# A change to a kernel

A Trainium2 kernel in raw Bass. Each change is traced through the code before it is run; then its result is given, and at the end why.

## The inputs

From the reference program:

~~~python
kernel_name = 'mk_perceiver_d1_seqx_r2_9c17eb'
~~~

The reference program's inputs, by name, type and shape:

~~~text
x: float32 [4, 128, 512]
ctx_1024: float32 [4, 2048, 512]
fside_1x1xSxS2_0: float32 [1, 1, 128, 2048]
L0_xattn_Wq: float32 [512, 512]
L0_xattn_Wk: float32 [512, 512]
L0_xattn_Wv: float32 [512, 512]
L0_xattn_Wo: float32 [512, 512]
L0_attn_lower_bound: float32 [512]
L0_attn_attn_norm_w: float32 [512]
L0_attn_w_i: float32 [512, 512]
L0_attn_w_f: float32 [512, 512]
L0_attn_w_g: float32 [512, 512]
L0_attn_g_norm_w: float32 [512]
L0_attn_w_o: float32 [512, 512]
L0_attn_mlp_norm_w: float32 [512]
L0_attn_w_gate: float32 [2816, 512]
L0_attn_w_down: float32 [512, 1408]
L0_ffn_Wr: float32 [512, 8]
L0_ffn_br: float32 [8]
L0_ffn_W1: float32 [8, 512, 2048]
L0_ffn_b1: float32 [8, 2048]
L0_ffn_W2: float32 [8, 2048, 512]
L0_ffn_b2: float32 [8, 512]
~~~

## The kernel

This version passes the check below. Parts that the changes do not touch are left out, as marked.

~~~python
from contextlib import ExitStack
import concourse.bass as bass
from concourse import mybir
F32 = mybir.dt.float32
F32R = mybir.dt.float32r
BF16 = mybir.dt.bfloat16
I32 = mybir.dt.int32
U32 = mybir.dt.uint32
ALU = mybir.AluOpType
ACT = mybir.ActivationFunctionType
AX = mybir.AxisListType
P = 128
B = 4
D = 512
DT = D // P
KEYS = 2048
HEADS = 16
DH = D // HEADS
QUAD = P // DH
QUADS = B * DT
# ... lines 21 to 25 left out
CHUNKS = KEYS // CHUNK
BANK = 512
EXPERTS = 8
HID = 2048
HT = HID // P
STACKS = 4
WIDTHS = (192, 176, 160, 128, 128, 128, 128, 128)
SLOTS = max(WIDTHS)
# ... lines 34 to 36 left out
COLS = {"i": DT * D, "f": DT * D, "g": DT * D, "o": DT * D, "gate": DT * 2 * INNER, "down": IT * D}
FIRST = {mat: sum(COLS[m] for m in MATS[:i]) for i, mat in enumerate(MATS)}
# ... lines 39 to 51 left out
    def __init__(self, sem, keys, by=1):
        self.sem, self.by, self.turn = sem, by, 0
        self.keys = [key if isinstance(key, tuple) else (key,) for key in keys]
        self.value = {key: (i + 1) * by for i, key in enumerate(self.keys)}
    def at(self, *key):
        return self.sem, self.value[key]
    def made(self, *key):
        assert self.keys[self.turn] == key, (self.keys[self.turn], key)
        self.turn += 1
        return self.sem, self.by
class Steps:
    def __init__(self, sem):
        self.sem, self.count = sem, 0
    def made(self):
        self.count += 1
        return self.sem, 1
    def last(self):
        return self.sem, self.count
class Ring:
    def __init__(self, banks, first=0):
        self.banks, self.turn, self.of = banks, first, {}
        self.freed = {w: None for w in banks}
    def take(self, use, freed):
        w = self.banks[self.turn % len(self.banks)]
        self.turn += 1
        return w, self.hold(w, use, freed)
    def restart(self):
        self.turn = 0
    def hold(self, w, use, freed):
        before, self.freed[w], self.of[use] = self.freed[w], freed, w
        return before
# ... lines 83 to 86 left out
        self.first = {mat: min(p for p, (m, _) in enumerate(self.pieces) if m == mat) for mat in mats}
# ... lines 88 to 96 left out
def perceiver_block(nc, a, out):
    with ExitStack() as life:
        def sb(name, shape, dt, stack=life):
            return stack.enter_context(nc.sbuf_tensor(name, shape, dt))
        def sem(name):
            return life.enter_context(nc.semaphore(name))
        def events(name, keys, by=1):
            return Events(sem(name), list(keys), by)
        psum = life.enter_context(nc.psum_tensor("psum", [P, 8, BANK], F32))
        ident = sb("ident", [P, P], F32)
# ... lines 107 to 109 left out
        x1 = sb("x1", [P, B, D], F32)
# ... lines 111 to 161 left out
        rows = lambda w: w.rearrange("(k p) n -> p k n", p=P)
# ... lines 163 to 183 left out
        def quarter(j, at=0):
            first = (j + at) % QUAD * DH
# ... lines 186 to 271 left out
        def projected_tiles(b):
            order = [("keys", c, m) for c in range(CHUNKS) for m in range(DT if c < CHUNKS - 1 else DT - 1)]
# ... lines 274 to 284 left out
        def tensor_attention(pe):
            def project_key_tile(b, c, m, ks=range(DT)):
                number, half = CHUNKS * b + c, c % 2
                if ks[0] == 0:
                    w, free = work.take(("keys", b, c, m), keys_copied.at(b, c, m))
# ... lines 290 to 301 left out
            def project_value_tile(b, kt, ks=range(DT)):
                half, t = kt // VTILES % 2, kt % VTILES
                if ks[0] == 0:
                    w, free = work.take(("values", b, kt), values_copied(b, kt))
# ... lines 306 to 317 left out
            def join_sums(b):
                window = WINDOWS[b]
                columns = len(window.sums)
                w, free = work.take(("mean", b), mean_ready.at(b))
# ... lines 322 to 325 left out
            def project_queries():
                for t in range(B):
                    w, free = work.take(("x", t), x_copied.at(t))
# ... lines 329 to 335 left out
                for g in range(DT):
                    w, free = work.take(("q", g), q_scaled.at(g))
# ... lines 338 to 345 left out
            def score(n, j, c):
# ... lines 347 to 350 left out
                w, free = scores.take((n, j, c), biased.at(n, j, c))
# ... lines 352 to 389 left out
            def turn_sums(n):
                w, free = (scores.take(("sums", n), sums_copied.at(n)) if n < QUADS - 1 else
# ... lines 392 to 462 left out
        def vector_attention(dve):
# ... lines 464 to 558 left out
            def ternary_step(b, tile):
                window = WINDOWS[b]
                if window.sum_at <= tile < window.sum_at + len(window.sums):
                    column = tile - window.sum_at
                    mat, part = window.sums[column]
                    width = COLS[mat] // window.parts
                    lo = (window.first[mat] + 1) * window.size + part * width
# ... lines 566 to 780 left out
        def sync_attention(sp):
# ... lines 782 to 801 left out
            def load_stack(n, j):
                place = stack_place(n, j)
# ... lines 804 to 814 left out
            def ternary_step(b, tile):
                window = WINDOWS[b]
                if tile == window.load_at:
                    sp.wait_ge(*turned.at(DT * b - 1, LAST))
                    for mat in window.mats:
                        source = rows(a[f"w_{mat}_t"])
                        lo = (window.first[mat] + 1) * window.size
# ... lines 822 to 824 left out
                for half, store_at in window.stores:
                    if tile == store_at:
                        count, size = len(window.pieces) // 2, window.size
                        first = half * count
                        lo = FIRST[window.mats[0]] + first * size
# ... lines 830 to 882 left out
        GATE_AT, STACKED = (16, 8, 0), 24
# ... lines 884 to 906 left out
        b1_all = sb("b1_all", [P, EXPERTS, HT], F32, region_2)
        b2_raw = sb("b2_raw", [STACKED, D], F32, region_2)
        b2_stack = sb("b2_stack", [STACKED, D], F32R, region_2)
        gate_stack = sb("gate_stack", [P, B, STACKED], F32R, region_2)
        iota_e = sb("iota_e", [P, EXPERTS], F32, region_2)
        later_e = sb("later_e", [P, EXPERTS], F32, region_2)
        allowed = sb("allowed", [P, EXPERTS], F32, region_2)
        iota_s = sb("iota_s", [P, SLOTS], F32, region_2)
        token = sb("token", [P, B * EXPERTS], F32, region_2)
        token_halves = sb("token_halves", [P, 2, B], F32, region_2)
        token_parts = sb("token_parts", [P, B, 2], BF16, region_2)
        before = sb("before", [P, P], BF16, region_2)
# ... lines 919 to 926 left out
        GROUPS = ((0, BANK), (BANK, BANK), (2 * BANK, INNER - 2 * BANK))
        SHARED = 1
        z_tiles = tuple(range(k0, min(k0 + QUAD, IT)) for k0 in range(0, IT, QUAD))
        Z_BY_VECTOR = 1
        ROW = D + 4
# ... lines 932 to 938 left out
        xm = sb("xm", [P, B, ROW], F32)
# ... lines 940 to 943 left out
        tokens = range(B)
# ... lines 945 to 994 left out
        last = QUADS - 1
# ... lines 996 to 1005 left out
        def tensor_recurrence(pe, turn_pair, multiply_pair, turn_sums, add_attention, add_attention_early):
            def take(use, *freed):
                w, free = eight.take(use, freed)
                if free is None:
                    ring = scores if w in scores.banks else work
                    free = (ring.freed[w] if w in ring.banks else weighted.at(last),)
                for one in free:
                    pe.wait_ge(*one)
                return w
# ... lines 1015 to 1054 left out
            def multiply_up(b, i):
                lo, count = GROUPS[i]
# ... lines 1057 to 1203 left out
        def vector_recurrence(dve, move_pair, spread_sums, copy_sums, finish, add_attention):
# ... lines 1205 to 1268 left out
            def swish_up(b, i):
                lo, count = GROUPS[i]
                part = z[:, b, lo:lo + count]
                dve.wait_ge(*up_sigmoid.at(b, i))
                dve.scalar_tensor_tensor(part, psum[:, eight.of["gate", b, i], 0:count], tok[:, 2, b:b + 1], part,
                                         ALU.mult, ALU.mult).then_inc(*up_swished.made(b, i))
            def gate_up(b, i):
                lo, count = GROUPS[i]
# ... lines 1277 to 1425 left out
        def scalar_recurrence(act, raise_head, move_pair):
# ... lines 1427 to 1467 left out
            def sigmoid_up(b, i):
                lo, count = GROUPS[i]
# ... lines 1470 to 1490 left out
            def copy_x2(b):
                act.wait_ge(*x2_turned.at(b))
                act.copy(xmT[:, :, tokens_of(b)],
                         psum[:, eight.of["x", b], :].rearrange("p (k t) -> p k t", k=DT)).then_inc(
# ... lines 1495 to 1604 left out
        def gpsimd_recurrence(pool):
            own = gpsimd_own
            def root(key, b, eps, width=D):
# ... lines 1608 to 1610 left out
                pool.tensor_scalar(dst, dst, 1.0 / width, eps, ALU.mult, ALU.add).then_inc(*own.made())
# ... lines 1612 to 1626 left out
            def least_centred(b):
                pool.wait_ge(*row_measured.at(1, b))
                pool.tensor_scalar(scalars("centred")[:, b:b + 1], meanvar[:, b, 1:2], 1e-6 * (1.0 + 1e-6),
                                   1e-6 * 1e-6 * 1e-5, ALU.mult, ALU.add).then_inc(*own.made())
            def least(key, b):
                dst = scalars(key)[:, b:b + 1]
                pool.wait_ge(*squared.at(key, b))
                pool.tensor_scalar(dst, dst, 1e-6 / D, 1e-6 * 1e-6, ALU.mult, ALU.add).then_inc(*own.made())
            def spread_rows(layer, b, rstd):
                pool.wait_ge(*row_measured.at(layer, b))
                pool.tensor_scalar(rstd, meanvar[:, b, 1:2], 1.0, 1e-5, ALU.mult, ALU.add).then_inc(*own.made())
# ... lines 1638 to 1655 left out
            def spread_quantum(b):
                pool.wait_ge(*quantum_ready.at("a", b))
                pool.tensor_copy(spread[:, b, :], scalars("a_quantum")[:, b:b + 1].broadcast_to([P, P])).then_inc(
# ... lines 1659 to 1678 left out
            def join_residual(b):
                pool.wait_ge(*o_added.at(b))
                pool.tensor_tensor(x1[:, b, :], x1[:, b, :], resid[:, b, :], ALU.add).then_inc(*x1_joined.made(b))
            def gate_up(b):
                lo, count = GROUPS[SHARED]
# ... lines 1684 to 1687 left out
            def split_b2():
                pool.wait_ge(*route_in.at("b2", GATE_AT[-1]))
                pool.tensor_copy(b2_stack[:, :], b2_raw[:, :]).then_inc(*own.made())
# ... lines 1691 to 1793 left out
        def sync_recurrence(sp, store_quad):
            lo, hi = FIRST["gate"], FIRST["down"]
            sp.wait_ge(*keys_projected.at(B - 1, CHUNKS - 1, DT - 1))
            sp.wait_ge(*ternary_stored.at(B - 1, 1))
            sp.dma_start(ternary[:, 0:lo], ternary_dram[:, 0:lo]).then_inc(*ternary_in.made("recurrence"))
            sp.wait_ge(*scored.at(last, QUAD - 1, UNITS - 1))
            sp.wait_ge(*attended_stored.at(QUADS - DT - 1))
            sp.dma_start(wo_sb[:, :, :], rows(a["wo"])).then_inc(*attended_in.made("wo"))
# ... lines 1802 to 1804 left out
            for n, key in enumerate(("attn_norm", "g_norm", "mlp_norm")):
                sp.dma_start(gains[:, n, :], a[key].rearrange("(o d) -> o d", o=1).broadcast_to([P, D])).then_inc(
# ... lines 1807 to 1809 left out
            sp.dma_start(ternary[:, lo:hi], ternary_dram[:, lo:hi]).then_inc(*wq_in.made("gate"))
# ... lines 1811 to 1818 left out
            sp.dma_start(br[:, :], a["br"].rearrange("(o e) -> o e", o=1).broadcast_to([P, EXPERTS])).then_inc(
                *route_in.made("br"))
            sp.dma_start(b1_all[:, :, :], a["b1_t"]).then_inc(*route_in.made("b1"))
            for at in GATE_AT:
                sp.dma_start(b2_raw[at:at + EXPERTS, :], a["b2"]).then_inc(*route_in.made("b2", at))
            for b in tokens:
                sp.wait_ge(*row_normed.at(2, b))
                sp.dma_start(xm_dram[b * P:(b + 1) * P, 0:D], xm[:, b, 0:D]).then_inc(*rows_out.made(b))
        h_high = sb("h_high", [P, HT, P], F32R)
        xg = sb("xg", [P, 2, 2, ROW], F32)
        xT = sb("xT", [P, 2, DT, SLOTS], F32)
# ... lines 1830 to 1835 left out
        b1 = sb("b1", [P, EXPERTS, HT], F32)
        b1_at = sb("b1_at", [P, EXPERTS, HT, EXPERTS], F32)
        apart = sb("apart", [P, B, 2], F32)
        onehot = sb("onehot", [P, 2 * B, EXPERTS], F32)
        gate = sb("gate", [P, B, EXPERTS], F32)
        gate_second = sb("gate_second", [P, B, EXPERTS], F32)
        gateT = sb("gateT", [STACKED, B * P], F32R)
        chosen = sb("chosen", [P, B, EXPERTS], BF16)
        keys_e = sb("keys_e", [P, EXPERTS], F32)
        ranked = sb("ranked", [P, EXPERTS], F32)
        order = sb("order", [P, EXPERTS], U32)
        order_f = sb("order_f", [P, EXPERTS], F32)
        over = sb("over", [P, EXPERTS], F32)
        load = sb("load", [P, 1], I32)
        same = sb("same", [P, EXPERTS, EXPERTS], F32)
        place = sb("place", [P, B, EXPERTS], F32)
        place_in = sb("place_in", [P, B, EXPERTS], F32)
# ... lines 1853 to 1858 stand in the diff
        out_rows = out.rearrange("b s d -> (b s) d")
        JOBS = [(r, 0, width) for r, width in enumerate(WIDTHS)]
        MAIN = len(JOBS)
        for r, width in enumerate(WIDTHS):
            JOBS += [(r, lo, min(P, B * P - lo)) for lo in range(width, B * P, P)]
        def tiles_of(q):
            width = JOBS[q][2]
# ... lines 1866 to 1873 stand in the diff
        each = range(len(JOBS))
        with_tiles = [(q, st) for q in each for st, _ in tiles_of(q)]
        wides = [q for q in each if wide(q)]
        pieces = [(q, i) for q in each for i in range(PIECES)]
        weights_in = [events(f"piece{i}_in", pieces[i::PLACES], 16) for i in range(PLACES)]
        narrows = [q for q in each if not wide(q)]
        HALVES_OF = [(j, s) for j in range(DT) for s in range(2)]
        high_made, low_made = (events(name, [(q, *half) for q in narrows for half in HALVES_OF])
                               for name in ("high_made", "low_made"))
        h_high_made, h_low_made = (events(name, [(q, g) for q in narrows for g in range(DT)])
                                   for name in ("h_high_made", "h_low_made"))
# ... lines 1885 to 1893 stand in the diff
        hidden_a = events("hidden_a", [(q, h) for q in each for h in range(1, HT, 2)])
        w2_used = events("w2_used", [(q, j) for q in each for j in range(DT - 1)])
        y_done = events("y_done", [(q, k) for q in each for k in range(DT if wide(q) else 1)])
        yT_v = events("yT_v", [(q, k) for q in wides for k in range(0, DT, 2)])
        yT_a = events("yT_a", [(q, k) for q in wides for k in range(1, DT, 2)])
        y_turned = events("y_turned", [(q, st) for q in wides for st, _ in tiles_of(q)])
# ... lines 1900 to 1908 stand in the diff
            return weights_in[place_of(q, i)].at(q, i)
        def rows_of(s):
            return slice(2 * s, 2 * s + 2)
        def last_tile(q):
            return tiles_of(q)[-1][0]
        def hidden_ready(q, h):
            return (hidden_a if h % 2 else hidden_v).at(q, h)
        def y_place(q, k):
            return psum[:, y_banks.of[q, k], 0:JOBS[q][2]]
        def tensor_experts(pe):
            pe.wait_ge(*routed_v.at("chosen"))
# ... lines 1920 to 1931 left out
            mm.then_inc(*routed_t.made("places"))
            def find_rows(q):
                w, free = spare_banks.take(("ids", q), ids_ready.at(q))
                pe.wait_ge(*picks.at(q))
                if free:
                    pe.wait_ge(*free)
                for st, count in tiles_of(q):
                    for b in tokens:
                        mm = pe.matmul(psum[0:count, w, 2 * st:2 * st + 2], pick[:, b, st * P:st * P + count],
                                       token_parts[:, b, :], start=(b == 0), stop=(b == B - 1))
                mm.then_inc(*ids_done.made(q))
            def turn_rows(q):
                for st, count in tiles_of(q):
                    w, free = spare_banks.take(("rows", q, st), rows_ready_v.at(q) if st else rows_ready_a.at(q))
                    if st == 0:
                        pe.wait_ge(*gathered.at(q, last_tile(q)))
                    if free:
                        pe.wait_ge(*free)
                    for k in range(DT):
                        mm = pe.transpose(psum[:, w, k * P:k * P + count], xg[0:count, q % 2, st, k * P:(k + 1) * P],
                                          ident[0:count, 0:count])
                    mm.then_inc(*rows_turned.made(q, st))
            def hidden_tile(q, h):
                width, piece = JOBS[q][2], place_of(q, h // 4)
# ... lines 1956 to 1962 stand in the diff
                if free:
                    pe.wait_ge(*free)
                for k in range(DT):
                    mm = pe.matmul(psum[:, w, 0:width], wring[piece][:, k, h % 4 * P:(h % 4 + 1) * P],
                                   xT[:, q % 2, k, 0:width], start=(k == 0), stop=(k == DT - 1))
                mm.then_inc(*hidden_done.made(q, h))
            def output_wide(q):
                width = JOBS[q][2]
                for k in range(DT):
                    _, free = y_banks.take((q, k), (yT_a if k % 2 else yT_v).at(q, k))
                    pe.wait_ge(*free)
# ... lines 1974 to 1984 left out
            def output_narrow(q):
                width = JOBS[q][2]
                w, free = y_banks.take((q, 0), y_ready_a.at(q))
                pe.wait_ge(*free)
                for h in range(HT):
# ... lines 1990 to 1997 left out
                    mm = pe.matmul(psum[0:width, w, :], h_low[:, h, 0:width], high, start=False, stop=(h == HT - 1))
                    if h % 4 == 3 and h < HT - 1:
                        mm.then_inc(*w2_used.made(q, h // 4))
                mm.then_inc(*y_done.made(q, 0))
            def turn_output(q):
                pe.wait_ge(*yT_v.at(q, DT - 2))
                pe.wait_ge(*yT_a.at(q, DT - 1))
                for st, count in tiles_of(q):
                    w, free = spare_banks.take(("y", q, st), y_ready_v.at(q) if st else y_ready_a.at(q))
                    pe.wait_ge(*free)
                    for k in range(DT):
# ... lines 2009 to 2014 stand in the diff
                    turn_rows(first)
                for q in range(first, end):
# ... lines 2017 to 2024 stand in the diff
                    if wide(q):
# ... lines 2026 to 2044 stand in the diff
                with pe.If_cmp(fullest, 0, "IS_GT"):
                    jobs(MAIN, len(JOBS))
        def vector_experts(dve):
            own = vector_own
            dve.wait_ge(*constants.at("router"))
            dve.wait_ge(*own.last())
            dve.tensor_tensor(apart[:, :, 0], best[:, :, 1], best[:, :, 0],
                              ALU.subtract).then_inc(*routed_v.made("apart"))
            dve.tensor_copy(xm[:, :, D:D + 2], best_at[:, :, 0:2]).then_inc(*own.made())
            dve.wait_ge(*own.last())
            for i in range(2):
                marked = dve.tensor_tensor(
                    onehot[:, i * B:(i + 1) * B, :],
                    iota_e[:, :].rearrange("p (o e) -> p o e", o=1).broadcast_to([P, B, EXPERTS]),
                    xm[:, :, D + i:D + i + 1].broadcast_to([P, B, EXPERTS]), ALU.is_equal)
            marked.then_inc(*own.made())
            dve.wait_ge(*own.last())
            dve.tensor_tensor(chosen[:, :, :], onehot[:, 0:B, :], onehot[:, B:2 * B, :],
                              ALU.add).then_inc(*routed_v.made("chosen"))
            dve.wait_ge(*routed_a.at("second"))
            dve.tensor_scalar(apart[:, :, 0], apart[:, :, 1], 1.0, None, ALU.add).then_inc(*own.made())
            dve.wait_ge(*own.last())
            dve.reciprocal(xm[:, :, D + 2], apart[:, :, 0]).then_inc(*own.made())
            dve.wait_ge(*own.last())
# ... lines 2069 to 2107 stand in the diff
                    marked = dve.tensor_scalar(pick[:, b, 0:width], iota_s[:, 0:width], float(lo),
                                               place_r[:, b, r:r + 1], ALU.add, ALU.is_equal)
                marked.then_inc(*picks.made(q))
            def copy_ids(q):
                w = spare_banks.of["ids", q]
                if q >= IDS:
                    dve.wait_ge(*scattered.at(q - IDS, last_tile(q - IDS)))
                dve.wait_ge(*ids_done.at(q))
                for st, count in tiles_of(q):
                    summed = dve.tensor_scalar(row_id[0:count, q % IDS, st:st + 1], psum[0:count, w, 2 * st:2 * st + 1],
# ... lines 2118 to 2124 stand in the diff
                                    psum[:, spare_banks.of["rows", q, st], :].rearrange("p (k t) -> p k t", k=DT)
                                    [:, :, 0:count]).then_inc(*rows_ready_v.made(q))
            def gate_slots(q):
                r = JOBS[q][0]
                dve.wait_ge(*gathered.at(q, last_tile(q)))
                for st, count in tiles_of(q):
                    for i in range(2):
                        part = dve.scalar_tensor_tensor(
                            slot_gate[0:count, q % 2, st, i:i + 1], xg[0:count, q % 2, st, D + i:D + i + 1],
                            order_f[0:count, r:r + 1], xg[0:count, q % 2, st, D + 2 + i:D + 3 + i], ALU.is_equal,
                            ALU.mult)
                part.then_inc(*own.made())
                dve.wait_ge(*own.last())
                for st, count in tiles_of(q):
                    joined = dve.tensor_tensor(slot_gate[0:count, q % 2, st, 2:3], slot_gate[0:count, q % 2, st, 0:1],
                                               slot_gate[0:count, q % 2, st, 1:2], ALU.add)
                joined.then_inc(*gates_ready.made(q))
            def hidden_tile(q, h):
                r, _, width = JOBS[q]
                dve.wait_ge(*hidden_done.at(q, h))
                dve.tensor_scalar(hidden[:, h, 0:width], psum[:, hidden_banks.of["hidden", q, h], 0:width],
                                  b1[:, r, h:h + 1], 0.0, ALU.add, ALU.max).then_inc(*hidden_v.made(q, h))
            def low_weights(q, j, s):
                dve.wait_ge(*high_made.at(q, j, s))
                at = place_of(q, DT + j)
                dve.tensor_tensor(w_low[at][:, rows_of(s), :], wring[at][:, rows_of(s), :],
                                  w_high[j][:, rows_of(s), :].bitcast(F32),
                                  ALU.subtract).then_inc(*low_made.made(q, j, s))
            def low_hidden(q, g):
                width = JOBS[q][2]
                dve.wait_ge(*h_high_made.at(q, g))
                dve.tensor_tensor(h_low[:, 4 * g:4 * g + 4, 0:width], hidden[:, 4 * g:4 * g + 4, 0:width],
                                  h_high[:, 4 * g:4 * g + 4, 0:width].bitcast(F32),
                                  ALU.subtract).then_inc(*h_low_made.made(q, g))
            def copy_yT(q, k):
                dve.wait_ge(*y_done.at(q, k))
                dve.tensor_copy(yT[:, k, 0:JOBS[q][2]], y_place(q, k)).then_inc(*yT_v.made(q, k))
            def gate_output(q):
                st, count = tiles_of(q)[1]
                if q >= 2:
                    dve.wait_ge(*scattered.at(q - 2, last_tile(q - 2)))
                dve.wait_ge(*gates_ready.at(q))
                dve.wait_ge(*y_turned.at(q, st))
                dve.tensor_scalar(y_rows[0:count, q % 2, st, :], psum[0:count, spare_banks.of["y", q, st], :],
# ... lines 2169 to 2185 stand in the diff
                            low_weights(q, *half)
# ... lines 2187 to 2195 stand in the diff
                            if h >= 4 and h % 4 == 0:
                                low_hidden(q, h // 4 - 1)
                    if not wide(q):
                        low_hidden(q, DT - 1)
                    if q + 1 < end:
                        copy_rows(q + 1)
                        gate_slots(q + 1)
                    ahead = list(HALVES_OF[:4]) if q + 1 < end and not wide(q + 1) else []
                    for k in range(0, DT, 2):
                        for half in ahead[k:k + 2]:
                            low_weights(q + 1, *half)
                        if wide(q):
                            copy_yT(q, k)
            mark_picks(0)
            for i, part in enumerate((gate, gate_second)):
# ... lines 2211 to 2217 stand in the diff
            parts = [gate_stack[:, :, at:at + EXPERTS] for at in GATE_AT]
            dve.tensor_copy(parts[0], gate[:, :, :]).then_inc(*own.made())
            dve.tensor_copy(parts[2], gate[:, :, :])
            dve.wait_ge(*own.last())
            dve.tensor_tensor(parts[1], gate[:, :, :], parts[0].bitcast(F32),
                              ALU.subtract).then_inc(*routed_v.made("gate"))
# ... lines 2224 to 2240 stand in the diff
            with dve.register("fullest") as fullest:
                dve.reg_load(fullest, load[0:1, 0:1])
                with dve.If_cmp(fullest, 0, "IS_GT"):
                    mark_picks(MAIN)
                    copy_ids(MAIN)
                    jobs(MAIN, len(JOBS))
        def scalar_experts(act):
# ... lines 2248 to 2255 stand in the diff
                act.copy(xT[:, q % 2, :, 0:count],
                         psum[:, spare_banks.of["rows", q, 0], :].rearrange("p (k t) -> p k t", k=DT)
                         [:, :, 0:count]).then_inc(*rows_ready_a.made(q))
            def hidden_tile(q, h):
                r, _, width = JOBS[q]
                act.wait_ge(*hidden_done.at(q, h))
                act.activation(hidden[:, h, 0:width], psum[:, hidden_banks.of["hidden", q, h], 0:width], ACT.Relu,
                               bias=b1[:, r, h:h + 1]).then_inc(*hidden_a.made(q, h))
            def high_weights(q, j, s):
# ... lines 2265 to 2269 left out
                act.copy(w_high[j][:, rows_of(s), :], wring[at][:, rows_of(s), :]).then_inc(*high_made.made(q, j, s))
            def high_hidden(q, g):
                width = JOBS[q][2]
                act.wait_ge(*hidden_v.at(q, 4 * g + 2))
                act.wait_ge(*hidden_a.at(q, 4 * g + 3))
                act.copy(h_high[:, 4 * g:4 * g + 4, 0:width],
                         hidden[:, 4 * g:4 * g + 4, 0:width]).then_inc(*h_high_made.made(q, g))
            def copy_yT(q, k):
                act.wait_ge(*y_done.at(q, k))
                act.copy(yT[:, k, 0:JOBS[q][2]], y_place(q, k)).then_inc(*yT_a.made(q, k))
            def gate_output(q):
                count = tiles_of(q)[0][1]
                if q >= 2:
                    act.wait_ge(*scattered.at(q - 2, last_tile(q - 2)))
                act.wait_ge(*gates_ready.at(q))
                if wide(q):
                    act.wait_ge(*y_turned.at(q, 0))
                    w = spare_banks.of["y", q, 0]
                else:
                    act.wait_ge(*y_done.at(q, 0))
                    w = y_banks.of[q, 0]
                act.activation(y_rows[0:count, q % 2, 0, :], psum[0:count, w, :], ACT.Copy,
# ... lines 2292 to 2298 stand in the diff
                                high_weights(q, *half)
# ... lines 2300 to 2305 stand in the diff
                                high_hidden(q, h // 4)
                            if h + 1 in LATER_HALVES:
                                high_weights(q, *LATER_HALVES[h + 1])
                    if q + 1 < end:
                        copy_rows(q + 1)
                    ahead = list(HALVES_OF[:4]) if q + 1 < end and not wide(q + 1) else []
                    for k in range(1, DT, 2):
                        for half in ahead[k - 1:k + 1]:
                            high_weights(q + 1, *half)
                        if wide(q):
# ... lines 2316 to 2321 stand in the diff
            with act.register("fullest") as fullest:
                act.reg_load(fullest, load[0:1, 0:1])
                with act.If_cmp(fullest, 0, "IS_GT"):
                    jobs(MAIN, len(JOBS))
        def gpsimd_experts(pool):
# ... lines 2327 to 2333 stand in the diff
                    pool.indirect_dma_start(
                        xg[0:count, q % 2, st, :], None, xm_dram,
                        bass.IndirectOffsetOnAxis(ap=row_id[0:count, q % IDS, st:st + 1], axis=0),
                        bounds_check=B * P - 1).then_inc(*gathered.made(q, st))
            def scatter(q):
                if q == 0:
                    pool.wait_ge(*out_begun.at(B - 1))
                else:
                    pool.wait_ge(*scattered.at(q - 1, last_tile(q - 1)))
# ... lines 2343 to 2345 left out
                for st, count in tiles_of(q):
                    pool.indirect_dma_start(
                        out_rows, bass.IndirectOffsetOnAxis(ap=row_id[0:count, q % IDS, st:st + 1], axis=0),
                        y_rows[0:count, q % 2, st, :], None, bounds_check=B * P - 1,
                        compute_op=ALU.add).then_inc(*scattered.made(q, st))
            def jobs(first, end):
# ... lines 2352 to 2358 left out
                pool.wait_ge(*scattered.at(end - 1, last_tile(end - 1)))
            pool.wait_ge(*rows_out.at("meta"))
            jobs(0, MAIN)
            pool.wait_ge(*routed_v.at("load"))
# ... lines 2363 to 2366 left out
        def sync_experts(sp):
            sp.wait_ge(*routed_v.at("meta"))
            sp.dma_start(xm_dram[:, D:ROW].rearrange("(b p) i -> p b i", p=P), xm[:, :, D:ROW]).then_inc(
                *rows_out.made("meta"))
            sp.wait_ge(*routed_v.at("order"))
            def expert_at(r):
                return sp.value_load(order[0:1, r:r + 1], min_val=0, max_val=EXPERTS - 1)
            def load_piece(q, i, at):
                at_place = place_of(q, i)
                if PIECES * q + i >= PLACES:
# ... lines 2377 to 2381 left out
                    else:
                        sp.wait_ge(*y_done.at(used, DT - 1 if wide(used) else 0))
                if i < DT:
                    source = a["w1"][bass.ds(at, 1), :, i * D:(i + 1) * D].rearrange("e (k p) n -> p (e k) n", p=P)
                else:
                    lo = (i - DT) * DT * P
                    source = a["w2"][bass.ds(at, 1), lo:lo + DT * P, :].rearrange("e (h p) n -> p (e h) n", p=P)
                sp.dma_start(wring[at_place][:, :, :], source).then_inc(*weights_in[at_place].made(q, i))
            def load_job(q):
# ... lines 2391 to 2398 stand in the diff
                sp.dma_start(out[b], x1[:, b, :]).then_inc(*out_begun.made(b))
            for q in range(1, MAIN):
                load_job(q)
            sp.wait_ge(*routed_v.at("load"))
            with sp.register("fullest") as fullest:
                sp.reg_load(fullest, load[0:1, 0:1])
                with sp.If_cmp(fullest, 0, "IS_GT"):
                    for q in range(MAIN, len(JOBS)):
# ... lines 2407 to 2410 left out
        def _(engine):
# ... lines 2412 to 2415 left out
        def _(engine):
# ... lines 2417 to 2420 left out
        def _(engine):
# ... lines 2422 to 2425 left out
        def _(engine):
# ... lines 2427 to 2430 left out
        def _(engine):
# ... lines 2432 to 2459 left out
~~~

## The check

Each version is built for the chip and then run in the instruction-level simulator with its race detector on. The run must end, and the outputs must be finite and agree with the reference within bounds. A version can fail by a data race, a semaphore race, a deadlock, NaN or inf, wrong values, a read of memory that it has not written, or a refusal by the build. The simulator fills memory that was never written with NaN and refuses most reads of bytes that still belong to an earlier tile.

## Change 1, to the kernel above

~~~diff
--- before.py
+++ after.py
@@ -1853,6 +1853,7 @@
         place_at = sb("place_at", [P, B, EXPERTS, EXPERTS], F32)
         place_r = sb("place_r", [P, B, EXPERTS], F32)
         pick = sb("pick", [P, B, SLOTS], BF16)
+        first_pick = sb("first_pick", [P, B, SLOTS], F32)
         IDS = 4
         row_id = sb("row_id", [P, IDS, 2], U32)
         slot_gate = sb("slot_gate", [P, 2, 2, 3], F32)
@@ -1866,8 +1867,8 @@
             return [(st, min(P, width - st * P)) for st in range(-(-width // P))]
         def wide(q):
             return JOBS[q][2] > P
-        routed_v = events("routed_v", ["apart", "chosen", "meta", "order", "gate", "load", ("out", 0), ("out", 1), "b1",
-                                       ("out", 2), ("out", 3)])
+        routed_v = events("routed_v", ["apart", "chosen", "meta", "order", "first", "b1", "gate", "load",
+                                       *(("out", b) for b in tokens)])
         routed_t = events("routed_t", ["places", "gatesT", *(("b2", b) for b in tokens)])
         routed_a = events("routed_a", ["table", "second", "gatesT"])
         out_begun = events("out_begun", tokens, 16)
@@ -1885,9 +1886,9 @@
         picks = events("picks", each)
         ids_done, ids_ready = events("ids_done", each), events("ids_ready", each)
         gathered = events("gathered", with_tiles, 16)
-        rows_turned = events("rows_turned", with_tiles)
+        rows_turned = events("rows_turned", [*((0, k) for k in range(DT)), *(key for key in with_tiles if key[0])])
         rows_ready_a = events("rows_ready_a", each)
-        rows_ready_v = events("rows_ready_v", wides)
+        rows_ready_v = events("rows_ready_v", [q for q in wides if q])
         gates_ready = events("gates_ready", each)
         hidden_done = events("hidden_done", [(q, h) for q in each for h in range(HT)])
         hidden_v = events("hidden_v", [(q, h) for q in each for h in range(0, HT, 2)])
@@ -1900,9 +1901,11 @@
         y_ready_a, y_ready_v = events("y_ready_a", each), events("y_ready_v", wides)
         scattered = events("scattered", with_tiles, 16)
         hidden_banks, spare_banks, y_banks = Ring((0, 1, 2)), Ring((3, 6, 7)), Ring((4, 5))
-        TURN_AT, ID_AT, BEFORE_ROWS = 2, 5, 2
+        TURN_AT, ID_AT = 2, 5
+        FIRST_IDS, GATES_AT, B2_AT, SECOND_IDS = 2, 3, (4, 5), 7
         LATER_HALVES = {4: (2, 0), 6: (2, 1), 8: (3, 0), 10: (3, 1)}
-        b2_banks = ((hidden_banks, 0), (hidden_banks, 1), (y_banks, 4), (y_banks, 5))
+        b2_banks = (y_banks, y_banks, spare_banks, spare_banks)
+        first_banks = (y_banks, y_banks, spare_banks, spare_banks)
         def place_of(q, i):
             return (PIECES * q + i) % PLACES
         def arrived(q, i):
@@ -1956,7 +1959,7 @@
                 w, free = hidden_banks.take(("hidden", q, h), hidden_ready(q, h))
                 if h == 0:
                     pe.wait_ge(*rows_ready_a.at(q))
-                    if wide(q):
+                    if wide(q) and q:
                         pe.wait_ge(*rows_ready_v.at(q))
                 if h % 4 == 0:
                     pe.wait_ge(*arrived(q, h // 4))
@@ -2009,6 +2012,32 @@
                         mm = pe.transpose(psum[0:count, w, k * P:(k + 1) * P], yT[:, k, st * P:st * P + count],
                                           ident[:, :])
                     mm.then_inc(*y_turned.made(q, st))
+            def pick_rows():
+                width = JOBS[0][2]
+                pe.wait_ge(*routed_v.at("first"))
+                for k, ring in enumerate(first_banks):
+                    w, _ = ring.take(("first", k), rows_ready_a.at(0))
+                    for b in tokens:
+                        mm = pe.matmul(psum[:, w, 0:width], xm[:, b, k * P:(k + 1) * P], first_pick[:, b, 0:width],
+                                       start=(b == 0), stop=(b == B - 1))
+                    mm.then_inc(*rows_turned.made(0, k))
+            def turn_gates():
+                w, free = spare_banks.take("gatesT", routed_a.at("gatesT"))
+                pe.wait_ge(*routed_v.at("gate"))
+                pe.wait_ge(*free)
+                for b in tokens:
+                    mm = pe.transpose(psum[0:STACKED, w, b * P:(b + 1) * P], gate_stack[:, b, :].bitcast(F32),
+                                      ident[:, :])
+                mm.then_inc(*routed_t.made("gatesT"))
+            def product_b2(b):
+                w, free = b2_banks[b].take(("b2", b), routed_v.at("out", b))
+                if b == 0:
+                    pe.wait_ge(*routed_a.at("gatesT"))
+                pe.wait_ge(*free)
+                for lo, end in ((0, P), (P, P + SLOTS), (P + SLOTS, D)):
+                    mm = pe.matmul(psum[:, w, lo:end], gateT[:, b * P:(b + 1) * P], b2_stack[:, lo:end], start=True,
+                                   stop=True)
+                mm.then_inc(*routed_t.made("b2", b))
             def jobs(first, end):
                 if first:
                     find_rows(first)
@@ -2017,8 +2046,16 @@
                     for h in range(HT):
                         if h == TURN_AT and q > first and wide(q - 1):
                             turn_output(q - 1)
-                        if h == ID_AT and q + 1 < end:
+                        if h == (ID_AT if q else SECOND_IDS) and q + 1 < end:
                             find_rows(q + 1)
+                        if q == 0:
+                            if h == FIRST_IDS:
+                                find_rows(0)
+                            if h == GATES_AT:
+                                turn_gates()
+                            if h in B2_AT:
+                                for b in (0, 1) if h == B2_AT[0] else (2, 3):
+                                    product_b2(b)
                         hidden_tile(q, h)
                     if q + 1 < end:
                         turn_rows(q + 1)
@@ -2026,19 +2063,7 @@
                         output_wide(q)
                     else:
                         output_narrow(q)
-            find_rows(0)
-            pe.wait_ge(*routed_v.at("gate"))
-            for b in tokens:
-                mm = pe.transpose(psum[0:STACKED, 2, b * P:(b + 1) * P], gate_stack[:, b, :].bitcast(F32), ident[:, :])
-            mm.then_inc(*routed_t.made("gatesT"))
-            hidden_banks.hold(2, "gatesT", routed_a.at("gatesT"))
-            for b, (ring, w) in enumerate(b2_banks):
-                ring.hold(w, ("b2", b), routed_v.at("out", b))
-                if b == 0:
-                    pe.wait_ge(*routed_a.at("gatesT"))
-                pe.matmul(psum[:, w, :], gateT[:, b * P:(b + 1) * P], b2_stack[:, :], start=True,
-                          stop=True).then_inc(*routed_t.made("b2", b))
-            turn_rows(0)
+            pick_rows()
             jobs(0, MAIN)
             with pe.register("fullest") as fullest:
                 pe.reg_load(fullest, load[0:1, 0:1])
@@ -2069,39 +2094,55 @@
             dve.tensor_tensor(xm[:, :, D + 3], apart[:, :, 1], xm[:, :, D + 2],
                               ALU.mult).then_inc(*routed_v.made("meta"))
             counts = psum[:, 1, 2 * B * EXPERTS:(2 * B + 1) * EXPERTS]
+            flat_place, flat_in = (rows[:, :, :].rearrange("p b e -> p (b e)") for rows in (place, place_in))
+            def place_by_rank(lo, end):
+                n = end - lo
+                dve.tensor_tensor(place_at[:, :, lo:end, :],
+                                  same[:, lo:end, :].rearrange("p (o r) e -> p o r e", o=1).broadcast_to(
+                                      [P, B, n, EXPERTS]),
+                                  place[:, :, :].rearrange("p b (o e) -> p b o e", o=1).broadcast_to(
+                                      [P, B, n, EXPERTS]), ALU.mult).then_inc(*own.made())
+                dve.wait_ge(*own.last())
+                dve.tensor_reduce(place_r[:, :, lo:end], place_at[:, :, lo:end, :], AX.X,
+                                  ALU.add).then_inc(*own.made())
+                dve.wait_ge(*own.last())
             dve.wait_ge(*routed_t.at("places"))
             dve.scalar_tensor_tensor(keys_e[:, :], counts, float(EXPERTS), later_e[:, :], ALU.mult,
                                      ALU.add).then_inc(*own.made())
-            dve.wait_ge(*own.last())
+            dve.tensor_tensor(flat_place, psum[:, 1, B * EXPERTS:2 * B * EXPERTS], token[:, :],
+                              ALU.add).then_inc(*own.made())
+            dve.wait_ge(own.sem, own.count - 1)
             dve.max(ranked[:, :], keys_e[:, :]).then_inc(*own.made())
-            dve.wait_ge(*own.last())
+            dve.wait_ge(own.sem, own.count - 1)
+            dve.tensor_tensor(flat_in, psum[:, 1, 0:B * EXPERTS], flat_place, ALU.subtract).then_inc(*own.made())
+            dve.wait_ge(own.sem, own.count - 1)
+            dve.tensor_tensor(same[:, :, :],
+                              keys_e[:, :].rearrange("p (o e) -> p o e", o=1).broadcast_to([P, EXPERTS, EXPERTS]),
+                              ranked[:, :].rearrange("p (r o) -> p r o", o=1).broadcast_to([P, EXPERTS, EXPERTS]),
+                              ALU.is_equal).then_inc(*own.made())
+            dve.wait_ge(own.sem, own.count - 1)
+            dve.tensor_tensor(place_in[:, :, :], place_in[:, :, :], chosen[:, :, :], ALU.mult).then_inc(*own.made())
             dve.max_index(order[:, :], ranked[:, :], keys_e[:, :]).then_inc(*routed_v.made("order"))
-            dve.tensor_tensor(place[:, :, :].rearrange("p b e -> p (b e)"),
-                              psum[:, 1, B * EXPERTS:2 * B * EXPERTS],
-                              token[:, :], ALU.add).then_inc(*own.made())
-            dve.wait_ge(*own.last())
-            dve.tensor_tensor(place_in[:, :, :].rearrange("p b e -> p (b e)"), psum[:, 1, 0:B * EXPERTS],
-                              place[:, :, :].rearrange("p b e -> p (b e)"), ALU.subtract).then_inc(*own.made())
-            dve.tensor_copy(order_f[:, :], order[:, :])
-            dve.wait_ge(*own.last())
-            dve.tensor_tensor(place_in[:, :, :], place_in[:, :, :], chosen[:, :, :], ALU.mult).then_inc(*own.made())
             dve.wait_ge(*own.last())
             dve.tensor_tensor(place[:, :, :], place[:, :, :], place_in[:, :, :], ALU.add).then_inc(*own.made())
-            dve.tensor_tensor(same[:, :, :],
-                              order_f[:, :].rearrange("p (r o) -> p r o", o=1).broadcast_to([P, EXPERTS, EXPERTS]),
-                              iota_e[:, :].rearrange("p (o e) -> p o e", o=1).broadcast_to([P, EXPERTS, EXPERTS]),
-                              ALU.is_equal).then_inc(*own.made())
             dve.wait_ge(*own.last())
-            dve.tensor_tensor(place_at[:, :, :, :],
-                              same[:, :, :].rearrange("p (o r) e -> p o r e", o=1).broadcast_to(
-                                  [P, B, EXPERTS, EXPERTS]),
-                              place[:, :, :].rearrange("p b (o e) -> p b o e", o=1).broadcast_to(
-                                  [P, B, EXPERTS, EXPERTS]), ALU.mult).then_inc(*own.made())
+            place_by_rank(0, 1)
+            for b in tokens:
+                marked = dve.tensor_scalar(first_pick[:, b, 0:JOBS[0][2]], iota_s[:, 0:JOBS[0][2]],
+                                           place_r[:, b, 0:1], None, ALU.is_equal)
+            marked.then_inc(*routed_v.made("first"))
+            dve.tensor_tensor(b1_at[:, :, :, :],
+                              b1_all[:, :, :].rearrange("p (o e) h -> p o h e", o=1).broadcast_to(
+                                  [P, EXPERTS, HT, EXPERTS]),
+                              same[:, :, :].rearrange("p r (o e) -> p r o e", o=1).broadcast_to(
+                                  [P, EXPERTS, HT, EXPERTS]), ALU.mult).then_inc(*own.made())
             dve.wait_ge(*own.last())
-            dve.tensor_reduce(place_r[:, :, :].rearrange("p b r -> p (b r)"),
-                              place_at[:, :, :, :].rearrange("p b r e -> p (b r) e"), AX.X,
-                              ALU.add).then_inc(*own.made())
-            dve.wait_ge(*own.last())
+            dve.tensor_reduce(b1[:, :, :].rearrange("p r h -> p (r h)"),
+                              b1_at[:, :, :, :].rearrange("p r h e -> p (r h) e"), AX.X,
+                              ALU.add).then_inc(*routed_v.made("b1"))
+            dve.wait_ge(*routed_v.at("order"))
+            dve.tensor_copy(order_f[:, :], order[:, :])
+            place_by_rank(1, EXPERTS)
             def mark_picks(q):
                 r, lo, width = JOBS[q]
                 for b in tokens:
@@ -2118,7 +2159,7 @@
                                                psum[0:count, w, 2 * st + 1:2 * st + 2], None, ALU.add)
                 summed.then_inc(*ids_ready.made(q))
             def copy_rows(q):
-                if wide(q):
+                if wide(q) and q:
                     st, count = tiles_of(q)[1]
                     dve.wait_ge(*rows_turned.at(q, st))
                     dve.tensor_copy(xT[:, q % 2, :, P:P + count],
@@ -2169,17 +2210,14 @@
                                   slot_gate[0:count, q % 2, st, 2:3], None, ALU.mult).then_inc(*y_ready_v.made(q))
             def add_b2(b):
                 dve.wait_ge(*routed_t.at("b2", b))
-                dve.tensor_tensor(x1[:, b, :], psum[:, b2_banks[b][0].of["b2", b], :], x1[:, b, :],
+                dve.tensor_tensor(x1[:, b, :], psum[:, b2_banks[b].of["b2", b], :], x1[:, b, :],
                                   ALU.add).then_inc(*routed_v.made("out", b))
             def jobs(first, end):
                 for q in range(first, end):
-                    if q == first:
+                    if q == first and q:
                         copy_rows(q)
                         gate_slots(q)
-                    if q == 0:
-                        add_b2(2)
-                        add_b2(3)
-                    if q + 1 < end:
+                    if q + 1 < end and q:
                         mark_picks(q + 1)
                     if q == first and not wide(q):
                         for half in HALVES_OF[:4]:
@@ -2187,9 +2225,17 @@
                     for h in range(0, HT, 2):
                         if h == TURN_AT and q > first and wide(q - 1):
                             gate_output(q - 1)
-                        if h == ID_AT + 1 and q + 1 < end:
+                        if (q, h) == (0, SECOND_IDS + 1):
+                            gate_slots(0)
+                        if h == (ID_AT if q else SECOND_IDS) + 1 and q + 1 < end:
                             copy_ids(q + 1)
                         hidden_tile(q, h)
+                        if (q, h) == (0, FIRST_IDS):
+                            copy_ids(0)
+                            mark_picks(1)
+                        if q == 0 and h in (B2_AT[0], B2_AT[0] + 2):
+                            for b in (0, 1) if h == B2_AT[0] else (2, 3):
+                                add_b2(b)
                         if not wide(q):
                             if h in LATER_HALVES:
                                 low_weights(q, *LATER_HALVES[h])
@@ -2211,7 +2257,6 @@
                 halves = dve.tensor_tensor(part[:, :, :], onehot[:, i * B:(i + 1) * B, :],
                                            xm[:, :, D + 2 + i:D + 3 + i].broadcast_to([P, B, EXPERTS]), ALU.mult)
             halves.then_inc(*own.made())
-            copy_ids(0)
             dve.wait_ge(*own.last())
             dve.tensor_tensor(gate[:, :, :], gate[:, :, :], gate_second[:, :, :], ALU.add).then_inc(*own.made())
             dve.wait_ge(*own.last())
@@ -2224,17 +2269,6 @@
             dve.tensor_tensor(over[:, :], ranked[:, :], allowed[:, :], ALU.is_gt).then_inc(*own.made())
             dve.wait_ge(*own.last())
             dve.tensor_reduce(load[:, :], over[:, :], AX.X, ALU.max).then_inc(*routed_v.made("load"))
-            add_b2(0)
-            add_b2(1)
-            dve.tensor_tensor(b1_at[:, :, :, :],
-                              b1_all[:, :, :].rearrange("p (o e) h -> p o h e", o=1).broadcast_to(
-                                  [P, EXPERTS, HT, EXPERTS]),
-                              same[:, :, :].rearrange("p r (o e) -> p r o e", o=1).broadcast_to(
-                                  [P, EXPERTS, HT, EXPERTS]), ALU.mult).then_inc(*own.made())
-            dve.wait_ge(*own.last())
-            dve.tensor_reduce(b1[:, :, :].rearrange("p r h -> p (r h)"),
-                              b1_at[:, :, :, :].rearrange("p r h e -> p (r h) e"), AX.X,
-                              ALU.add).then_inc(*routed_v.made("b1"))
             dve.wait_ge(*routed_v.at("b1"))
             jobs(0, MAIN)
             dve.wait_ge(*routed_v.at("load"))
@@ -2248,8 +2282,16 @@
             act.activation(slot_gate[0:1, 0, 0, 0:1], ident[0:1, 0:1], ACT.Exp).then_inc(*routed_a.made("table"))
             act.wait_ge(*routed_v.at("apart"))
             act.activation(apart[:, :, 1], apart[:, :, 0], ACT.Exp).then_inc(*routed_a.made("second"))
-            act.wait_ge(*routed_t.at("gatesT"))
-            act.copy(gateT[:, :], psum[0:STACKED, 2, :]).then_inc(*routed_a.made("gatesT"))
+            def copy_gates():
+                act.wait_ge(*routed_t.at("gatesT"))
+                act.copy(gateT[:, :], psum[0:STACKED, spare_banks.of["gatesT"], :]).then_inc(
+                    *routed_a.made("gatesT"))
+            def copy_picked():
+                width = JOBS[0][2]
+                for k, ring in enumerate(first_banks):
+                    act.wait_ge(*rows_turned.at(0, k))
+                    copied = act.copy(xT[:, 0, k, 0:width], psum[:, ring.of["first", k], 0:width])
+                copied.then_inc(*rows_ready_a.made(0))
             def copy_rows(q):
                 count = tiles_of(q)[0][1]
                 act.wait_ge(*rows_turned.at(q, 0))
@@ -2292,7 +2334,7 @@
                                scale=slot_gate[0:count, q % 2, 0, 2:3]).then_inc(*y_ready_a.made(q))
             def jobs(first, end):
                 for q in range(first, end):
-                    if q == first:
+                    if q == first and q:
                         copy_rows(q)
                         if not wide(q):
                             for half in HALVES_OF[:4]:
@@ -2300,6 +2342,8 @@
                     for h in range(1, HT, 2):
                         if h == TURN_AT + 1 and q > first and wide(q - 1):
                             gate_output(q - 1)
+                        if (q, h) == (0, GATES_AT):
+                            copy_gates()
                         hidden_tile(q, h)
                         if not wide(q):
                             if h % 4 == 3:
@@ -2316,6 +2360,7 @@
                             copy_yT(q, k)
                     if not wide(q):
                         gate_output(q)
+            copy_picked()
             act.wait_ge(*routed_v.at("b1"))
             jobs(0, MAIN)
             act.wait_ge(*routed_v.at("load"))
@@ -2327,7 +2372,8 @@
             own = gpsimd_own
             def gather(q):
                 if q >= 2:
-                    pool.wait_ge(*rows_turned.at(q - 2, last_tile(q - 2)))
+                    if q > 2:
+                        pool.wait_ge(*rows_turned.at(q - 2, last_tile(q - 2)))
                     pool.wait_ge(*gates_ready.at(q - 2))
                 pool.wait_ge(*ids_ready.at(q))
                 for st, count in tiles_of(q):
@@ -2391,8 +2437,6 @@
                 at = expert_at(JOBS[q][0])
                 for i in range(PIECES):
                     load_piece(q, i, at)
-                    if (q, i) == (0, BEFORE_ROWS - 1):
-                        sp.wait_ge(*gathered.at(0, last_tile(0)))
             load_job(0)
             for b in tokens:
                 sp.wait_ge(*routed_v.at("out", b))
~~~

### Trace

1. The diff, hunk by hunk.
- `first_pick` is added: [P, 4, 192] F32, 3072 bytes a partition.
- `routed_v` is reordered, with "first" added and "b1" moved earlier.
- `rows_turned` gets (0,0..3) for job 0, and `rows_ready_v` loses job 0.
- The step constants, `b2_banks` and `first_banks` change.
- PE: `pick_rows`, `turn_gates` and `product_b2` are added. `find_rows(0)`, the gate transposes and the b2 products move inside job 0.
- DVE: the placing block is rewritten and b1 moves up. `copy_ids(0)`, `gate_slots(0)`, `mark_picks(1)` and `add_b2` move into job 0.
- ACT: `copy_gates` and `copy_picked` are added.
- Pool: `gather(2)` drops its `rows_turned` wait. SP: the `gathered.at(0, ...)` wait in `load_job` goes.

2. Event order. DVE makes apart, chosen, meta, order (`max_index`), first, b1, then gate and load, then out 0 to 3 inside job 0. The new list has that order. `rows_turned` is made (0,0) to (0,3) by `pick_rows`, then (1,0), (1,1) and so on by `turn_rows`. PE's `routed_t` remains places, gatesT, b2 0..3. No assertion in `made` fires.

3. DVE waits of `own.count - 1`. Let c1 be keys_e and c2 flat_place.
- The wait for c1 precedes `max` (c3), which reads keys_e.
- The wait for c2 precedes flat_in (c4).
- The wait for c3 precedes `same` (c5), which reads ranked.
- The wait for c4 precedes the chosen product (c6).
- The full wait precedes place (c7), and another precedes `place_by_rank(0, 1)`.

Could c2 satisfy a wait meant for c1? One engine makes both, and the Trainium skill's PSUM page describes that queue as strict FIFO. Each reader therefore has its producer. `max_index` reads ranked after c3, and `order_f` is copied after a wait on "order".

4. Values. `same` is now `keys_e == ranked`, where it was `order_f == iota_e`. Keys are `counts * 8 + later_e`. With the tie-breaker distinct per expert, each rank matches one expert, as the max_index form did. `place_r[:, :, 0:1]` comes from a [P,4,1,8] reduce, the rest from [P,4,7,8]; both have four dims. `first_pick` compares iota_s with place_r, which is `mark_picks` with lo 0. The matmul gives [128 features, 192 slots] per k, the layout of xT. Every token seems to hold a place: place plus chosen times (in minus place). Gathered and picked rows agree.

5. Banks, run by hand. `pick_rows` takes 4, 5, 3, 6. Is ignoring `free` safe? These are the first takes of the y and spare rings, and the old code also entered these banks with no free. Earlier readers lie before the routing that "first" follows, although their lines are left out. Hidden tiles 0, 1, 2 take banks 0, 1, 2. Bank 1 held the counts; DVE's reads of it (keys_e, flat_place, flat_in) precede "first", which PE has awaited.

6. Spare ring onward.
- h=2: `find_rows(0)` takes 7.
- h=3: gatesT takes 3, freed by `rows_ready_a(0)`.
- h=5: b2 2 takes 6 (`rows_ready_a(0)`) and b2 3 takes 7 (`ids_ready(0)`).
- h=7: `find_rows(1)` takes 3 after gatesT is copied.
- `turn_rows(1)` takes 6 and 7 after out 2 and out 3.
- y ring: b2 0 and 1 take 4 and 5 after `rows_ready_a(0)`; `output_wide(0)` takes them after out 0 and out 1.

Each `free` used without an `if` is non-None. The single increment on the last `copy_picked` covers four ACT copies, ACT being FIFO.

7. Does the interleave close a cycle? PE h=0 needs ACT's copy, which needs PE's picks, which need DVE "first"; ACT's "second" comes before that. PE h=2 waits picks(0), made before DVE enters job 0. PE h=3 waits gate, also made before. PE h=4 waits ACT `copy_gates`, placed before ACT's tile 3 and after tile 1. DVE tile 2 waits hidden_done(0,2), then `copy_ids(0)` finds ids_done already issued, then `mark_picks(1)` runs. PE h=5's b2 3 needs ids_ready(0), from DVE after tile 2, and PE issued tile 2 earlier. PE h=7 needs picks(1) and gatesT. DVE h=8 does `gate_slots(0)` on gathered(0), which needs only ids_ready(0) and meta, then `copy_ids(1)`. SP waits out 0..3 (DVE h=4 and 6) only after all of job 0's loads, and no longer waits for gathered(0). No cycle.

8. Overwrites. `mark_picks(1)` rewrites `pick` after `copy_ids(0)` has waited ids_done(0), so find_rows(0)'s reads are over. `gather(2)` rewrites xg half 0 whose only job 0 reader is now `gate_slots(0)`; gates_ready(0) is still awaited. xT half 0 is rewritten for job 2 behind rows_turned(2), which PE issues after job 0's hidden tiles.

9. Removed waits and moved reads. `b1_all` is now read before `add_b2`. Is its DMA covered? DVE waits `constants.at("router")`; the lines that make it are left out. The pool's `split_b2` waits route_in for the last b2, which counts b1 too, and PE's b2 read needs the same chain. Not contradicted. PE also newly reads xm's feature columns as a matmul operand; routing follows from the transposed normalised rows, but that transpose's operand is left out. Without the SP wait, the later wring pieces load earlier, still after "order", as pieces 0 and 1 did.

10. Legality. `pick_rows` has F32 on both sides, 192 columns, one bank. `product_b2` writes columns 0–128, 128–320 and 320–512, each with `start=True`. The Trainium skill's PSUM page says a start clears bits over the bank, not data, and nothing accumulates across the pieces, so the results stay. The space total cannot be formed; growth is 3 KiB.

11. Weighing. No printed line shows a failure. The riskiest new access is PE's write of banks 4, 5, 3, 6 and its read of xm straight after "first"; `pe.wait_ge(*routed_v.at("first"))` closes it, as far as printed. What remains is unseen: the cover for b1_all and xm, and SBUF room. The forecast is a pass.

Verdict before the run: it passes the check (chance of passing: 77 in 100).

### Result

The version passed the check. It also gave the right result on a Trainium2 chip.

## Why change 1 passed

A near version failed with a semaphore race:

~~~text
SemaphoreRace: DVE (I-12466) waits for semaphore $239 gathered >= 32, which can be met by Pool (I-17035) (incremented it to 16), Pool (I-17038) (incremented it to 32) and also by Pool (I-17042) (incremented it to 48), Pool (I-17045) (incremented it to 64): on hardware the wait may pass after either.
~~~

From that version to this one:

~~~diff
--- before.py
+++ after.py
@@ -1903,5 +1903,5 @@
         hidden_banks, spare_banks, y_banks = Ring((0, 1, 2)), Ring((3, 6, 7)), Ring((4, 5))
         TURN_AT, ID_AT = 2, 5
-        FIRST_IDS, GATES_AT, B2_AT, SECOND_IDS, FIRST_GATES = 2, 3, (4, 5), 7, 10
+        FIRST_IDS, GATES_AT, B2_AT, SECOND_IDS = 2, 3, (4, 5), 7
         LATER_HALVES = {4: (2, 0), 6: (2, 1), 8: (3, 0), 10: (3, 1)}
         b2_banks = (y_banks, y_banks, spare_banks, spare_banks)
@@ -2226,8 +2226,8 @@
                         if h == TURN_AT and q > first and wide(q - 1):
                             gate_output(q - 1)
+                        if (q, h) == (0, SECOND_IDS + 1):
+                            gate_slots(0)
                         if h == (ID_AT if q else SECOND_IDS) + 1 and q + 1 < end:
                             copy_ids(q + 1)
-                        if (q, h) == (0, FIRST_GATES):
-                            gate_slots(0)
                         hidden_tile(q, h)
                         if (q, h) == (0, FIRST_IDS):
~~~

The easiest place to break is the shared `gathered` semaphore. `gate_slots(0)` waits for `gathered.at(0, last_tile(0))`, which is 32 because job 0 has two tiles at 16 each. `gather(1)` raises the same semaphore to 48 and 64.

What holds it back is `pool.wait_ge(*ids_ready.at(q))`, and `ids_ready` for job 1 comes only from DVE's `copy_ids(1)`. This version calls `gate_slots(0)` at h = `SECOND_IDS + 1` = 8, just before `copy_ids(q + 1)` at the same h. DVE has therefore passed the wait for 32 before job 1's gathers can start.

The near version called `gate_slots(0)` at `FIRST_GATES` = 10, after `copy_ids(1)` at h = 8. Its message says that DVE's wait for `gathered >= 32` could be met by Pool I-17035 and I-17038 (16, 32) and also by I-17042 and I-17045 (48, 64). The message does not name `gather(1)`, but the order of `with_tiles` puts its two tiles at 48 and 64, so the later pair is that gather.

The rule comes from the message and from the Trainium skill's DMA page: two DMAs in flight on one semaphore can let a wait pass before the earlier data has landed. In the kernel before the change, `gate_slots(0)` ran at the start of job 0, ahead of `copy_ids(1)`.

The trace in hindsight. The forecast was right. Step 7 wrote down the deciding order, `gate_slots(0)` on gathered(0), "then `copy_ids(1)`", but tested it only for a cycle. No step asked whether gather 1's increments could meet the wait for 32. Step 11 ranked the bank writes and the xm read after "first" as the riskiest instead.

Step 1 is loose: `gate_slots(0)`, `mark_picks(1)` and two of the `add_b2` calls already stood in job 0 of `jobs` and only move later within it. The slots in steps 5 and 6 recount: spare 3, 6, 7, 3, 6, 7, 3, then 6 and 7.

Step 9 rested on left-out lines for b1_all and xm, step 5 for earlier readers of the banks, and step 4 guessed a distinct tie-breaker. The pass, in the simulator and on the chip, settles these for this run, along with the SBUF room.

To carry over. When a change moves a wait on a DMA semaphore shared by successive jobs, find what releases the next job's DMAs on it and check that their increments are ordered after the wait, or after the increments that the wait counts.
